# A change to a kernel

A Trainium2 kernel in raw Bass. Each change is traced through the code before it is run; then its result is given, and at the end why.

## The inputs

From the reference program:

~~~python
kernel_name = 'mk_decoder_postln_d1_seqx_r2_d645f7'
~~~

The reference program's inputs, by name, type and shape:

~~~text
x: float32 [32, 100, 512]
ctx_1024: float32 [32, 722, 512]
L0_attn_Wq: float32 [512, 512]
L0_attn_Wk: float32 [512, 512]
L0_attn_Wv: float32 [512, 512]
L0_attn_Wo: float32 [512, 512]
L0_attn_bo: float32 [512]
L0_attn_w: float32 [16]
L0_attn_v: float32 [16]
L0_xattn_Wq: float32 [512, 512]
L0_xattn_bq: float32 [512]
L0_xattn_Wk: float32 [512, 512]
L0_xattn_bk: float32 [512]
L0_xattn_Wv: float32 [512, 512]
L0_xattn_bv: float32 [512]
L0_xattn_Wo: float32 [512, 512]
L0_xattn_bo: float32 [512]
L0_ffn_w_gate: int32 [1536, 512]
L0_ffn_w_up: int32 [1536, 512]
L0_ffn_w_down: int32 [512, 1536]
~~~

## The kernel

This version passes the check below. Parts that the changes do not touch are left out, as marked.

~~~python
from contextlib import ExitStack
import math
import concourse.bass as bass
from concourse import mybir
B, T, S, D, H = 32, 100, 722, 512, 16
ROW = 768
HD = D // H
F = 1536
P = 128
KD = D // P
KF = F // P
N = B * T
# ... lines 13 to 15 left out
HALF = GT // 2
HALF_P = P // 2
QUADS = H // 4
# ... lines 19 to 32 left out
def wait(eng, sem, value):
    if isinstance(value, int) and value <= 0:
        return
    eng.wait_ge(sem, value)
# ... lines 37 to 41 left out
def col(base, width):
    return slice(base, base + width) if isinstance(base, int) else bass.ds(base, width)
def products(pe, out, terms, chunks, lhs, rhs):
    last = None
# ... lines 46 to 60 left out
    def load(sp, which=every):
# ... lines 62 to 78 left out
def phase_self_attention(nc, sem, passed, xT, wq, wk, wv, w, v, v_d, rows_d, o_d, x, bo, bq, x1_d, cq_d, raws, cross_w,
# ... lines 80 to 89 left out
    HH = H // 2
    BLOCKS = P // 32
# ... lines 92 to 98 left out
    with ExitStack() as ctx, ExitStack() as of_attention, ExitStack() as of_units, ExitStack() as of_outputs:
# ... lines 100 to 125 left out
        turned = sb("turned", [P, BLOCKS, H, 32])
        pT = [wv_raw[:, :, :].rearrange("p k n -> p (k n)").rearrange("p (a h r) -> p a h r", a=BLOCKS, r=32),
              sb("pT", [P, BLOCKS, H, 32])]
        neg_max = sb("neg_max", [T, 2, H])
        rowsum, inv = sb("rowsum", [T, 2, HH]), sb("inv", [T, 2, HH])
        oo = [sb(f"o{i}", [P, QUADS, T]) for i in range(2)]
        qk = [sb(n, [P, KD, RING * HALF + EXTRA]) for n in "qk"]
        late_turned = nc.alloc_sbuf_tensor_at("A_late_turned", [P, BLOCKS, H, 32], F32, offset=nc.sbuf_base)
        ps_s = ctx.enter_context(nc.psum_tensor("A_ps_s", [P, 4, 512], F32))
# ... lines 135 to 149 left out
        s_done, rel_done, max_done = (sem("A_" + n) for n in ("s_done", "rel_done", "max_done"))
        exp_done, inv_done, norm_done = (sem("A_" + n) for n in ("exp_done", "inv_done", "norm_done"))
        turn_done, pv_done, o_done = (sem("A_" + n) for n in ("turn_done", "pv_done", "o_done"))
# ... lines 153 to 163 left out
        def slot(s, i):
            first, last = units_before(s), units_before(s + 1)
# ... lines 166 to 228 left out
        with nc.Block() as block:
# ... lines 230 to 394 left out
            def _(pool):
# ... lines 396 to 414 left out
                def copy_diagonal(b, splits):
# ... lines 416 to 419 left out
                    for a in range(BLOCKS):
                        rows = slice(32 * a, 32 * (a + 1))
# ... lines 422 to 493 left out
            def _(act):
                def high_w(n, k):
# ... lines 496 to 500 left out
                    raw = (staging[1], wv_raw)[n - 1]
# ... lines 502 to 524 left out
                def exps(b, half):
                    act.wait_ge(max_done, 2 * b + half + 1)
                    wait(act, inv_done, 2 * (b - 1) + half + 1)
                    for i in range(HH):
                        h = HH * half + i
                        head = e[b % 2][0:T, h, 0:T]
                        act.activation(head, head, ACT.Exp, bias=neg_max[:, b % 2, h:h + 1],
                                       accum_out=rowsum[:, half, i:i + 1]).then_inc(exp_done, 1)
                def take_result(b):
                    act.wait_ge(pv_done, b + 1)
                    wait(act, o_stored[b % 2], 16 * (b // 2))
                    act.activation(oo[b % 2][:, :, :], ps_o[:, :].rearrange("p (m t) -> p m t", m=QUADS)[:, :, 0:T],
                                   ACT.Copy).then_inc(o_done, 1)
# ... lines 538 to 609 left out
            def _(dve):
                def low_w(n):
                    for k in range(KD):
# ... lines 613 to 619 left out
                        raw = (staging[1], wv_raw)[n - 1]
# ... lines 621 to 639 left out
                def scale(b):
# ... lines 641 to 652 left out
                def invert_sums(b, half):
                    dve.wait_ge(exp_done, H * b + HH * (half + 1))
                    wait(dve, norm_done, 2 * (b - 1) + half + 1)
                    dve.reciprocal(inv[:, half, :], rowsum[:, half, :]).then_inc(inv_done, 1)
                def turn_blocks(b, half):
                    dve.wait_ge(norm_done, 2 * b + half + 1)
                    wait(dve, moved, 16 * MOVES * (turned_last_by(b) + 1))
                    wait(dve, diag_done, BLOCKS * (turned_last_by(b) + 1))
                    if b == TWO_FROM:
                        dve.wait_ge(unit_done, UNITS * (NG - 1))
                    dve.transpose(own_turned(b)[:, :, HH * half:HH * (half + 1), :].rearrange("p j h r -> p h j r"),
                                  e[b % 2][:, HH * half:HH * (half + 1), :].rearrange("p h (j r) -> p h j r", r=32))\
                       .then_inc(turn_done, 1)
# ... lines 666 to 671 left out
                def normalise(n):
                    dve.wait_ge(rstd_done, n + 1)
                    if n == 0:
                        dve.wait_ge(pv_done, B - 1)
                    if n >= TT and n % TT == 0:
                        dve.wait_ge(x1_stored, 16 * (n // TT))
                    dve.tensor_scalar(x1[:, n % TT, :], r[n % 2][:, :], mv[n % 2][:, 0:1], rstd[n % 2][:, 0:1],
                                      ALU.subtract, ALU.mult).then_inc(x1_done, 1)
                def norm_tile(g, i):
# ... lines 681 to 685 left out
                    dve.tensor_tensor(r[s][:, :], ps_y[s][:, :], xb[:, i, :], ALU.add).then_inc(r_done, 1)
# ... lines 687 to 691 left out
                    dve.tensor_scalar(var_eps[s][:, :], mv[s][:, 1:2], EPS, None, ALU.add).then_inc(eps_done, 1)
# ... lines 693 to 715 left out
                def scale_q(g):
                    for u in range(QU):
# ... lines 718 to 721 left out
                        dve.tensor_scalar(qo[:, u // 2, u % 2 * HALF:(u % 2 + 1) * HALF], ps_q[u % 4][:, 0:HALF],
                                          bq_c[:, u // 2:u // 2 + 1], ISQ, ALU.add, ALU.mult).then_inc(qf_done, 1)
# ... lines 724 to 786 left out
            def _(pe):
# ... lines 788 to 809 left out
                def scores(b):
# ... lines 811 to 813 left out
                    for m in range(QUADS):
                        for j in range(4):
                            r = slice(HD * j, HD * (j + 1))
                            last = pe.matmul(ps_s[0:T, j, m * T:(m + 1) * T], qk[0][r, m, first:first + T], qk[1][r, m, first:first + T],
                                             start=True, stop=True, tile_position=(HD * j, 0))
                    last.then_inc(s_done, 1)
                def weighted_sum(b):
                    pe.wait_ge(v_loaded[b % 3], 16 * (b // 3 + 1))
                    wait(pe, o_done, b)
                    pe.wait_ge(moved, 16 * MOVES * (b + 1))
                    pe.wait_ge(diag_done, BLOCKS * (b + 1))
                    for bank in range(QUADS):
                        for m in range(4):
                            c = (4 * m + bank) * HD
                            last = pe.matmul(ps_o[HD * m:HD * (m + 1), bank * P:(bank + 1) * P], vs[b % 3][:, c:c + HD],
                                             pT[b % 2][0:T, :, 4 * bank + m, :], start=True, stop=True, tile_position=(0, HD * m))
                    last.then_inc(pv_done, 1)
# ... lines 831 to 837 left out
                def transpose_x1(g, i):
# ... lines 839 to 841 left out
                    for k in range(KD):
                        last = pe.transpose(ps_tx[n % 2][:, k * P:(k + 1) * P], x1[:, i, k * P:(k + 1) * P],
                                            ident[:, :])
                    last.then_inc(tx_done, 1)
# ... lines 846 to 880 left out
                for g in range(NG):
# ... lines 882 to 886 left out
                    if g == 0:
                        pe.wait_ge(w_low_c, 2 * KD)
                        pe.wait_ge(o_done, B)
                    project_q(g)
    return cross, ident, minus_half, *largest, ctx0, q_stored, (w_loaded[1:], first_loaded, wq_loaded)
def phase_cross_and_feed_forward(nc, sem, passed, ctxT, cq_d, held, bk, bv, o_d, x1_d, wo, bo, w_gate, w_up, w_down, biggest, out):
    ST = -(-S // P)
    LAST = S - (ST - 1) * P
# ... lines 895 to 900 left out
    PAIRS = H // 2
    KU = 2 * QUADS
    BLOCKS = P // 32
    QB = T // BLOCKS
    RUN = ST * 32
    FOURS = (B - 2) // 4
    FOURTH_V_STEP = (5, 7, 8, 9, 11)
# ... lines 908 to 910 left out
    STEPS = PAIRS * B
    SUM_AFTER = 6
    V_STEP = (5, 6, 7, 9, 10, 11)
    PIECE_STEP = (6, 7, 10, 11)
    FIRST = -4
    MAIN = STEPS - 4
    TAIL = MAIN // 2 - 2
    SLOTS = 4
    USED_ONCE = 16
    RESULT_AT = {1: QUADS * B - 2, 5: QUADS * B - 1}
# ... lines 921 to 923 left out
    with ExitStack() as ctx:
        W, ident, minus_half, biggest1, biggest_all, inexact, ctx0, q_stored, (wo_loaded, first_loaded, q_loaded) = held
# ... lines 926 to 945 left out
        craw = [inputs(f"D_craw{i}", [P, S]) for i in range(2)]
        tails_raw = inputs("D_tails_raw", [P, 2, 3 * P])
# ... lines 948 to 954 stand in the diff
        turned = [rest(f"D_turned{i}", [P, BLOCKS, 4, RUN]) for i in range(2)]
# ... lines 956 to 963 stand in the diff
        bo_b = even("E_bo_b", [P, D])
# ... lines 965 to 991 left out
        with ExitStack() as of_attention:
            ps_s = of_attention.enter_context(nc.psum_tensor("D_ps_s", [P, 4 * PARTS * BANK_HALF], F32))
# ... lines 994 to 1006 left out
        q_high, q_low = sem("D_q_high"), sem("D_q_low")
        u_done, k_high, k_low, v_done = sem("D_u_done"), sem("D_k_high"), sem("D_k_low"), sem("D_v_done")
# ... lines 1009 to 1018 stand in the diff
            return 16 * BLOCKS * BLOCKS * (quad // QUADS + 1)
# ... lines 1020 to 1027 left out
        def values_taken(b, n=None):
            taken = sum(ST + shares(a) - is_fourth(a) for a in range(b))
            return taken + (0 if n is None else n + 1 + (shares(b) and n == ST - 1))
        unit_at, sum_at, piece_at, queries_at, tail_at = {}, {}, {}, {}, {}
# ... lines 1032 to 1034 left out
        for b in range(B):
            for u in range(KU):
                unit_at.setdefault(PAIRS * b + u - KEYS_AHEAD, []).append(("k", b, u))
            for i in range(ST - is_fourth(b)):
                step = FOURTH_V_STEP[i] if is_fourth(b) else V_STEP[i]
# ... lines 1040 to 1046 left out
        every_step = range(FIRST, STEPS + SUM_AFTER)
        units_of_pair = {s: sorted(unit_at.get(s, []) + unit_at.get(s + 1, [])) for s in every_step if s % 2 == 0}
        turn, unit_count, before = {}, {}, []
        for s in every_step:
            for item in ([("o", sum_at[s], 0)] if sum_at.get(s, TAIL) < TAIL else []) + units_of_pair.get(s, []):
                turn[item] = len(before)
                before.append(item)
                if item[0] != "o":
                    unit_count[item] = len(unit_count) + 1
        def bank(*item):
            return ps_p[0] if item[0] == "o" and item[1] >= TAIL else ps_p[turn[item] % 2]
        def wait_bank(pe, *item):
# ... lines 1059 to 1065 stand in the diff
            kind, b, n = before[turn[item] - 2]
            if kind == "k":
                pe.wait_ge(k_low, KU * b + n + 1)
# ... lines 1069 to 1075 stand in the diff
        all_max, flagged = sem("E_all_max"), sem("E_flagged")
        bo_loaded = sem("E_bo_loaded")
# ... lines 1078 to 1116 left out
        with nc.Block() as block:
            @block.sync
            def _(sp):
                c_rows = ctxT.rearrange("b (k p) t -> b p k t", p=P)
                o_rows = o_d.rearrange("(m p) t -> p m t", p=P)
                q_rows = cq_d.rearrange("(m p) t -> p m t", p=P)
# ... lines 1123 to 1125 left out
                def load_tails(q, k):
# ... lines 1127 to 1129 left out
                    sp.dma_start(shared[:, :, 0:LAST], c_rows[4 * q + 2:4 * q + 5, :, k, FULL:S].rearrange("b p t -> p b t"))\
# ... lines 1131 to 1134 left out
                    sp.dma_start(shared[:, 2, P - THIRD:P - THIRD + LAST - 2 * THIRD], c_rows[4 * q + 5, :, k, FULL + 2 * THIRD:S])\
                      .then_inc(t_loaded[k % 2], 16)
# ... lines 1137 to 1150 stand in the diff
                            sp.dma_start(pT[quad % 2][32 * j:32 * (j + 1), a, :, :],
                                         turned[quad % 2][32 * a:32 * (a + 1), j, :, :]).then_inc(moved_sem(quad), 16)
                eo_rows = o_d.rearrange("(k p) t -> p k t", p=P)
                def load_o(g):
                    if later(g):
                        sp.wait_ge(o_low, split_before(g))
                    sp.dma_start(oraw[:, :, :], eo_rows[:, :, col(g * GT, GT)]).then_inc(o_loaded, 16)
# ... lines 1158 to 1187 left out
                sp.dma_start(bk_c[:, :], bk).then_inc(b_loaded, 16)
                sp.dma_start(bv_c[:, :], bv).then_inc(b_loaded, 16)
# ... lines 1190 to 1213 stand in the diff
                    if b % 4 == 1 and b // 4 < FOURS:
                        load_tails(b // 4, 3)
# ... lines 1216 to 1218 left out
                        load_wo(0)
                    if b % 4 == 3 and (b + 1) // 4 < FOURS:
# ... lines 1221 to 1232 stand in the diff
                        load_first_outputs(1)
                last = QUADS * B - 1
                move(last - 4)
                sp.dma_start(bo_b[:, :], bo.rearrange("(a n) -> a n", a=1).broadcast_to([P, D])).then_inc(bo_loaded, 16)
                def load_first_x1(i):
                    sp.dma_start(first_x1[i], x1_d[col(i * P, P), :])\
                      .then_inc(x1_loaded[i % 2] if i < TT - 1 else x1_last_loaded, 16)
                for i in range(TT - 1):
                    load_first_x1(i)
                move(last - 3)
                store(B - 2)
                move(last - 2)
# ... lines 1245 to 1248 left out
                move(last - 1)
# ... lines 1250 to 1252 left out
                move(last)
# ... lines 1254 to 1270 left out
                    store_out(NG - 1, i)
                sp.wait_ge(out_stored[0], 16 * ((TT + 1) // 2) * NG)
# ... lines 1273 to 1288 stand in the diff
                    pool.tensor_tensor(low, raw, high.bitcast(F32), ALU.subtract).then_inc(q_low, 1)
                def split_piece(b, k):
# ... lines 1291 to 1293 left out
                    pool.tensor_copy(cs[b % 2][0][:, k, 0:S], craw[k % 2][:, :]).then_inc(c_high, 1)
                    pool.wait_ge(c_high, KD * b + k + 1)
                    pool.tensor_tensor(cs[b % 2][1][:, k, 0:S], craw[k % 2][:, :],
                                       cs[b % 2][0][:, k, 0:S].bitcast(F32), ALU.subtract).then_inc(c_low, 1)
# ... lines 1298 to 1307 left out
                last = QUADS * B - 1
                def add_bias(g, i):
# ... lines 1310 to 1315 left out
                    rows = x1_rows(g, i)
                    pool.tensor_tensor(rows, rows, bo_b[:, :], ALU.add).then_inc(x1b_done, 1)
                def rstd_of(name, n):
                    pool.wait_ge(eps_done[name], n + 1)
                    wait(pool, normed[name], n)
                    pool.tensor_tensor(rstd[name][:, :], var_eps[name][:, :], minus_half[:, :], ALU.pow)\
                        .then_inc(rstd_done[name], 1)
                def low_h(g):
                    for u in range(HU):
# ... lines 1325 to 1330 stand in the diff
                        pool.wait_ge(h_done, n + 1)
                        cols = slice(h * HALF, (h + 1) * HALF)
# ... lines 1333 to 1338 left out
                def body(g):
                    low_h(g)
                    for i in range(TT):
                        add_bias(g + 1, i)
                        rstd_of("b", TT * g + i)
                        rstd_of("a", TT * (g + 1) + i)
                pool.memset(tails_raw[:, :, :], 0.0).then_inc(t_clear, 1)
                pool.wait_ge(q_stored, 64 * NG)
                for i in range(2):
                    pool.memset(fourth[i][:, :], 0.0).then_inc(consts, 1)
                    pool.memset(e[i][:, :, S:ST * P], 0.0).then_inc(consts, 1)
# ... lines 1350 to 1353 left out
                pool.wait_ge(all_max, 1)
# ... lines 1355 to 1362 stand in the diff
                        split_piece(b, k)
                    for q, k, low in tail_at.get(s, []):
                        split_tails(q, k, low)
                    if s >= MAIN - 2:
                        for k in range(2 * (s - MAIN + 2), min(2 * (s - MAIN + 2) + 2, KD - 1)):
                            low_of(acts, acts_raw, o_high, k, o_low)
# ... lines 1369 to 1383 stand in the diff
                low_h(NG - 1)
                for i in range(TT):
                    rstd_of("b", TT * (NG - 1) + i)
            @block.scalar
            def _(act):
                def take_keys(b, u):
# ... lines 1390 to 1392 left out
                    act.activation(ks[0][:, m % 2, first:end], bank("k", b, u)[:, 0:end - first], ACT.Identity,
                                   bias=bk_c[:, m:m + 1]).then_inc(k_high, 1)
                def take_values(b, i):
                    rows = P if i < ST - 1 else LAST
                    act.wait_ge(u_done, unit_count["v", b, i])
                    if i == 0:
                        wait(act, pv_done, QUADS * (b - 1))
                    act.activation(vs[b % 2][0:rows, i, :], bank("v", b, i)[0:rows, 0:D], ACT.Copy).then_inc(v_done, 1)
                    if shares(b) and i == ST - 1:
                        q, j = of_four(b)
                        first = THIRD * j
                        size = min(THIRD, LAST - first)
# ... lines 1405 to 1425 stand in the diff
                act.sem_inc(c_high, KD)
# ... lines 1427 to 1429 left out
                def take_units(kind, s):
# ... lines 1431 to 1455 stand in the diff
                        act.wait_ge(gu_done, HU * g)
                    for i in range(TT):
                        cols = slice(i * P, (i + 1) * P)
                        act.activation(acts[0][:, :, cols], oraw[:, :, cols], ACT.Copy).then_inc(o_high, 1)
                def high_x2(g, i):
                    act.wait_ge(t_done, TT * g + i + 1)
                    act.activation(acts[0][:, :, i * P:(i + 1) * P],
                                   ps_t[i % 2][:, :].rearrange("p (k c) -> p k c", k=KD), ACT.Copy)\
                       .then_inc(th_done, 1)
                def silu_and_high(g, convert):
                    def high(u):
                        c, h = unit(u)
                        if not later(g) and u == 0:
# ... lines 1469 to 1474 stand in the diff
                    for u in range(HU):
# ... lines 1476 to 1478 left out
                        act.activation(gated[u % 2][:, :], ps_g[u % 2][:, 0:HALF], ACT.Silu, scale=FSCALE)\
# ... lines 1480 to 1487 left out
                    high(HU - 1)
# ... lines 1489 to 1511 stand in the diff
                            n = 2 * (s - MAIN + 5) + k
                            if n < KD:
                                high_of(wos, wo_raw, wo_loaded[n // 2], n, wo_high)
# ... lines 1515 to 1525 stand in the diff
                        act.activation(tile[n][:, :], w_int[n][:, :], ACT.Copy).then_inc(int_done, 1)
                    def body(g):
                        silu_and_high(g, convert)
# ... lines 1529 to 1544 stand in the diff
                with act.If(act.value_load(inexact[0:1, 0:1], min_val=0, max_val=1) == 0):
# ... lines 1546 to 1549 left out
            def _(dve):
                def maximum(n):
                    dve.wait_ge(s_done, n // 4 + 1)
# ... lines 1553 to 1577 stand in the diff
                dve.wait_ge(b_loaded, 32)
# ... lines 1579 to 1581 left out
                def low_keys(s):
                    for kind, b, u in unit_at.get(s, []):
                        if kind == "k":
                            m, (first, end) = u // 2, HALVES[u % 2]
                            dve.wait_ge(k_high, KU * b + u + 1)
                            dve.scalar_tensor_tensor(ks[1][:, m % 2, first:end], bank("k", b, u)[:, 0:end - first],
                                                     bk_c[:, m:m + 1], ks[0][:, m % 2, first:end].bitcast(F32),
                                                     ALU.add, ALU.subtract).then_inc(k_low, 1)
# ... lines 1590 to 1611 stand in the diff
                    dve.wait_ge(sum_done[name], n + 1)
# ... lines 1613 to 1616 left out
                    dve.tensor_scalar(var_eps[name][:, :], mv[name][:, 1:2], EPS, None, ALU.add)\
                       .then_inc(eps_done[name], 1)
                def normalise(name, n, dst):
                    dve.wait_ge(rstd_done[name], n + 1)
                    dve.tensor_scalar(dst, r[name][:, :], mv[name][:, 0:1], rstd[name][:, 0:1],
                                      ALU.subtract, ALU.mult).then_inc(normed[name], 1)
                def second_sum(g, i):
                    n = TT * g + i
                    dve.wait_ge(y_done, n + 1)
                    dve.wait_ge(x1b_done, n + 1)
                    add_and_stats("a", n, lambda dst: dve.tensor_tensor(dst, outputs_of(g, i), x1_rows(g, i), ALU.add))
# ... lines 1628 to 1650 left out
                def gate(g):
                    for u in range(HU):
# ... lines 1653 to 1655 left out
                        dve.scalar_tensor_tensor(gated[u % 2][:, :], ps_u[u % 2][:, 0:HALF], FSCALE, gated[u % 2][:, :],
                                                 ALU.mult, ALU.mult).then_inc(h_done, 1)
# ... lines 1658 to 1664 stand in the diff
                    for i in range(TT):
                        third_sum(g, i)
                        second_sum(g + 1, i)
# ... lines 1668 to 1675 left out
                def last_first_low():
                    dve.wait_ge(o_high, KD)
                    dve.tensor_tensor(acts[1][:, KD - 1, :], acts_raw[:, KD - 1, :], acts[0][:, KD - 1, :].bitcast(F32),
# ... lines 1679 to 1720 stand in the diff
                second_sum(0, 4)
# ... lines 1722 to 1729 left out
            def _(pe):
                def keys_unit(b, u):
                    m, (first, end) = u // 2, HALVES[u % 2]
                    wait_bank(pe, "k", b, u)
                    products(pe, bank("k", b, u)[:, 0:end - first], SPLIT, KD,
                             lambda a, k: W[0][a][:, k, m * P:(m + 1) * P],
                             lambda a, k: cs[b % 2][a][:, k, first:end]).then_inc(u_done, 1)
                def values_unit(b, i):
                    rows = P if i < ST - 1 else LAST
# ... lines 1739 to 1751 left out
                def scores(quad):
# ... lines 1753 to 1755 left out
                    pe.wait_ge(q_low, quad + 1)
                    pe.wait_ge(k_low, KU * b + 2 * m + 2)
                    wait(pe, exp_done, 4 * quad)
                    def part(a, passed_by=()):
                        first, end = a * PART, min(a * PART + PART, S)
                        for n, (q, k) in enumerate(SPLIT):
                            for j in range(4):
                                rows = slice(HD * j, HD * (j + 1))
                                last = pe.matmul(of_head[:, j, a, 0:end - first],
# ... lines 1765 to 1767 left out
                                if n == len(SPLIT) - 1 and j in passed_by:
                                    last.then_inc(left_bank, 1)
# ... lines 1770 to 1774 left out
                def weighted_sum(quad):
# ... lines 1776 to 1781 left out
                    for i in range(ST):
                        values = fourth[of_four(b)[0] % 2] if is_fourth(b) and i == ST - 1 else vs[b % 2][:, i, :]
                        for j in range(4):
                            c = m * P + j * HD
                            last = pe.matmul(out[HD * j:HD * (j + 1), 0:T], values[:, c:c + HD],
                                             pT[quad % 2][:, :, j, 32 * i:32 * i + QB],
                                             start=(i == 0), stop=(i == ST - 1), tile_position=(0, HD * j))
                    last.then_inc(pv_done, 1)
                last = QUADS * B - 1
                def project_o(g, i):
# ... lines 1792 to 1794 left out
                    elif i == 0:
                        pe.wait_ge(o_low, KD)
# ... lines 1797 to 1803 stand in the diff
                        wait(pe, sum_done["a"], n)
                    products(pe, outputs_of(g, i), SPLIT, KD, lambda a, k: acts[a][:, k, i * P:(i + 1) * P],
                             lambda a, k: wos[a][:, k, :]).then_inc(y_done, 1)
                def transpose_x2(g, i):
# ... lines 1808 to 1810 left out
                    for k in range(KD):
                        last = pe.transpose(ps_t[i % 2][:, k * P:(k + 1) * P], x2[:, i, k * P:(k + 1) * P],
                                            ident[:, :])
                    last.then_inc(t_done, 1)
                def feed_forward(w, view):
                    both = ((0, 0), (0, 1))
                    def gate_and_up(g):
                        for u in range(HU):
                            n, (c, h) = HU * g + u, unit(u)
                            if not later(g):
                                pe.wait_ge(exp_done, 2 * STEPS)
# ... lines 1822 to 1829 left out
                            for ps, which in ((ps_g, 0), (ps_u, 1)):
                                last = products(pe, ps[u % 2][:, 0:HALF], both, KD,
                                                lambda a, k: place(w, 2 * (c // 3) + which)[:, k, c % 3 * P:(c % 3 + 1) * P],
                                                lambda a, k: view(acts[a][:, k, h * HALF:(h + 1) * HALF]))
                            last.then_inc(gu_done, 1)
                            if u == 1:
                                transpose_x2(g, TT - 1)
                            if not later(g) and u in RESULT_AT:
                                weighted_sum(RESULT_AT[u])
                    def down(g, i, out=ps_d):
# ... lines 1840 to 1846 stand in the diff
                            pe.wait_ge(hl_done, HU * (g + 1))
                        if out is ps_y:
# ... lines 1849 to 1860 left out
                    pe.wait_ge(exp_done, 2 * STEPS - 2)
# ... lines 1862 to 1895 left out
        def sem(name):
            return ctx.enter_context(nc.semaphore(name))
# ... lines 1898 to 1911 left out
def kernel(x, ctx_1024, L0_attn_Wq, L0_attn_Wk, L0_attn_Wv, L0_attn_Wo, L0_attn_bo, L0_attn_w, L0_attn_v,
# ... lines 1913 to 1917 left out
    def columns(bias):
# ... lines 1919 to 1941 left out
~~~

## The check

Each version is built for the chip and then run in the instruction-level simulator with its race detector on. The run must end, and the outputs must be finite and agree with the reference within bounds. A version can fail by a data race, a semaphore race, a deadlock, NaN or inf, wrong values, a read of memory that it has not written, or a refusal by the build. The simulator fills memory that was never written with NaN and refuses most reads of bytes that still belong to an earlier tile.

## Change 1, to the kernel above

~~~diff
--- before.py
+++ after.py
@@ -948,7 +948,8 @@
         rest = Region(rest_at, nc.sbuf_usable_end)
         both_keys = rest("D_keys", [P, 4, S], F32R)
         ks = [both_keys[:, 2 * part:2 * part + 2, :] for part in range(2)]
-        qraw = rest("D_qraw", [P, QUADS, T])
+        qraw = rest("D_qraw", [P, 2, T])
+        sums = rest("D_turned_sums", [P, 2 * T])[:, 0:BLOCKS * 32].rearrange("p (j q) -> p j q", j=BLOCKS)
         qs = Split(rest, "D_queries", [P, 2, BLOCKS, 32])
         vs = [rest("D_values0", [P, ST, D]), None]
         e = [rest(f"D_e{i}", [P, 2, ST * P]) for i in range(2)]
@@ -956,8 +957,8 @@
         vs[1] = rest("D_values1", [P, ST, D])
         pT = [rest(f"D_pT{i}", [P, BLOCKS, 4, RUN]) for i in range(2)]
         oo = [rest(f"D_o{i}", [P, QUADS, T]) for i in range(2)]
-        columns = rest("D_columns", [P, 5, 4])
-        bk_c, bv_c, neg_max, rowsum, inv = (columns[:, n, :] for n in range(5))
+        columns = rest("D_columns", [P, 4, 4])
+        bk_c, bv_c, neg_max, rowsum = (columns[:, n, :] for n in range(4))
         even = Region(even_at, odd_at)
         acts = Split(even, "E_acts", [P, KD, GT])
         acts_raw = Region(even.at - 4 * KD * GT, even.at)("E_acts_raw", [P, KD, GT])
@@ -1009,10 +1010,13 @@
         s_done, max_done, exp_done = sem("D_s_done"), sem("D_max_done"), sem("D_exp_done")
         left_bank = sem("D_left_bank")
         inv_done, turn_done = sem("D_inv_done"), sem("D_turn_done")
-        norm_done = [sem("D_norm_done0"), sem("D_norm_done1")]
+        sums_turned, scaled = sem("D_sums_turned"), sem("D_scaled")
         moved = [sem(f"D_moved{m}") for m in range(QUADS)]
         pv_done, o_done = sem("D_pv_done"), sem("D_o_done")
         stored = [sem("D_stored0"), sem("D_stored1")]
+        GAP = 5
+        def inverse_of(tile):
+            return tile[:, :, 0, 0:GAP * 32].rearrange("p a (t c) -> p a t c", c=32)[:, :, :, QB:QB + GAP]
         def parts_of(n):
             return of_head[:, n % 4, :, 0:PART]
         def moved_count(quad):
@@ -1059,7 +1063,7 @@
             if item[0] == "o" and item[1] >= TAIL:
                 pe.wait_ge(k_low, KU * B)
                 pe.wait_ge(v_done, values_taken(B))
-                pe.wait_ge(o_done, item[1])
+                pe.wait_ge(scaled, item[1])
                 return
             if turn[item] < 2:
                 return
@@ -1069,7 +1073,7 @@
             elif kind == "v":
                 pe.wait_ge(v_done, values_taken(b, n))
             else:
-                pe.wait_ge(o_done, b + 1)
+                pe.wait_ge(scaled, b + 1)
         wo_high, wo_low = sem("E_wo_high"), sem("E_wo_low")
         int_loaded = [sem(f"E_int_loaded{i}") for i in range(SLOTS)]
         int_done = sem("E_int_done")
@@ -1137,14 +1141,15 @@
                 def load_q(quad):
                     b, m = quad // QUADS, quad % QUADS
                     if b < B:
-                        wait(sp, q_low, quad - QUADS + 1)
-                        sp.dma_start(qraw[:, m, :], q_rows[:, m, col(b * T, T)]).then_inc(q_loaded[m], 16)
+                        wait(sp, q_low, quad - 1)
+                        sp.dma_start(qraw[:, quad % 2, :], q_rows[:, m, col(b * T, T)]).then_inc(q_loaded[quad % 2], 16)
                 def store(b):
                     sp.wait_ge(o_done, QUADS * (b + 1))
                     sp.dma_start(o_rows[:, :, col(b * T, T)], oo[b % 2][:, :, :]).then_inc(stored[b % 2], 16)
                 def move(quad):
                     sp.wait_ge(turn_done, 4 * quad + 4)
-                    wait(sp, pv_done, quad - 1)
+                    sp.wait_ge(inv_done, quad + 1)
+                    wait(sp, scaled, quad - 1)
                     for d in range(1, BLOCKS):
                         for a in (0, 2, 1, 3):
                             j = (a + d) % BLOCKS
@@ -1190,24 +1195,24 @@
                 load_ctx(1, 0)
                 load_ctx(1, 1)
                 sp.wait_ge(q_stored, 64 * NG)
-                for m in range(QUADS):
-                    load_q(m)
+                load_q(0)
+                load_q(1)
                 load_ctx(1, 2)
                 load_ctx(1, 3)
                 sp.wait_ge(t_clear, 1)
                 load_tails(0, 0)
                 load_tails(0, 1)
-                load_q(QUADS)
-                load_q(QUADS + 1)
+                load_q(2)
                 for b in range(B - 1):
                     if b > 0:
                         move(QUADS * b - 1)
-                        load_q(QUADS * b + 5)
+                    load_q(QUADS * b + 3)
+                    if b > 0:
                         load_ctx(b + 1, 3)
                     if b % 4 == 1 and b // 4 < FOURS:
                         load_tails(b // 4, 2)
                     move(QUADS * b)
-                    load_q(QUADS * b + 6)
+                    load_q(QUADS * b + 4)
                     if b + 2 < B:
                         load_ctx(b + 2, 0)
                         load_ctx(b + 2, 1)
@@ -1221,12 +1226,12 @@
                         load_tails((b + 1) // 4, 0)
                         load_tails((b + 1) // 4, 1)
                     move(QUADS * b + 1)
-                    load_q(QUADS * b + 7)
+                    load_q(QUADS * b + 5)
                     if b + 2 == B:
                         load_wo(1)
                         load_first_outputs(0)
                     move(QUADS * b + 2)
-                    load_q(QUADS * b + 8)
+                    load_q(QUADS * b + 6)
                     if b + 2 < B:
                         load_ctx(b + 2, 2)
                     if b + 2 == B:
@@ -1273,16 +1278,15 @@
                 sp.wait_ge(out_stored[1], 16 * (TT // 2) * NG)
             @block.gpsimd
             def _(pool):
-                def normalise_first(s):
-                    pool.wait_ge(inv_done, 2 * s + 1)
-                    head = e[s % 2][:, 0, 0:S]
-                    pool.tensor_scalar(head, head, inv[:, 2 * (s % 2):2 * (s % 2) + 1], None, ALU.mult)\
-                        .then_inc(norm_done[0], 1)
+                def add_values_bias(quad):
+                    b, m = quad // QUADS, quad % QUADS
+                    pool.wait_ge(scaled, quad + 1)
+                    rows = oo[b % 2][:, m, :]
+                    pool.tensor_scalar(rows, rows, bv_c[:, m:m + 1], None, ALU.add).then_inc(o_done, 1)
                 def block_queries(quad):
-                    b, m = quad // QUADS, quad % QUADS
-                    pool.wait_ge(q_loaded[m], USED_ONCE + 16 * (b + 1))
+                    pool.wait_ge(q_loaded[quad % 2], USED_ONCE + 16 * (quad // 2 + 1))
                     wait(pool, s_done, quad - 1)
-                    raw = qraw[:, m, :].rearrange("p (a q) -> p a q", a=BLOCKS)
+                    raw = qraw[:, quad % 2, :].rearrange("p (a q) -> p a q", a=BLOCKS)
                     high, low = (qs[part][:, quad % 2, :, 0:QB] for part in range(2))
                     pool.tensor_copy(high, raw).then_inc(q_high, 1)
                     pool.wait_ge(q_high, quad + 1)
@@ -1325,6 +1329,7 @@
                         n, (c, h) = HU * g + u, unit(u)
                         if not later(g) and u == 0:
                             pool.wait_ge(turn_done, 2 * STEPS)
+                            pool.wait_ge(inv_done, QUADS * B)
                         if not later(g) and u in TURNED_FREE:
                             pool.wait_ge(pv_done, TURNED_FREE[u] + 1)
                         pool.wait_ge(hh_done, n + 1)
@@ -1355,8 +1360,8 @@
                 pool.partition_all_reduce(biggest_all[:, :], biggest1[:, :], P, bass.bass_isa.ReduceOp.max)\
                     .then_inc(all_max, 1)
                 for s in range(-PAIRS, MAIN):
-                    if s >= 0:
-                        normalise_first(s)
+                    if s in sum_at:
+                        add_values_bias(sum_at[s])
                     if s in queries_at:
                         block_queries(queries_at[s])
                     for b, k in piece_at.get(s, []):
@@ -1369,15 +1374,11 @@
                 pool.wait_ge(bo_loaded, 16)
                 for i in range(3):
                     add_bias(0, i)
-                normalise_first(MAIN)
+                add_values_bias(last - 4)
                 rstd_of("a", 0)
-                normalise_first(MAIN + 1)
                 add_bias(0, 3)
-                rstd_of("a", 1)
-                normalise_first(STEPS - 2)
-                rstd_of("a", 2)
-                normalise_first(STEPS - 1)
-                rstd_of("a", 3)
+                for i in range(1, 4):
+                    rstd_of("a", i)
                 add_bias(0, 4)
                 rstd_of("a", 4)
                 groups(pool, body)
@@ -1405,21 +1406,17 @@
                         act.activation(fourth[q % 2][first:first + size, :],
                                        bank("v", b, i)[P - THIRD:P - THIRD + size, 0:D], ACT.Copy).then_inc(v_done, 1)
                 def exps(n):
-                    act.wait_ge(max_done, 2 * (n // 2) + 2)
+                    act.wait_ge(max_done, n + 1)
                     wait(act, turn_done, 2 * (n // 2) - 2)
+                    wait(act, sums_turned, n // 4)
                     act.activation(e[n // 2 % 2][:, n % 2, 0:PARTS * PART].rearrange("p (a c) -> p a c", a=PARTS),
                                    parts_of(n), ACT.Exp, bias=neg_max[:, n % 4:n % 4 + 1],
                                    accum_out=rowsum[:, n % 4:n % 4 + 1]).then_inc(exp_done, 1)
-                def normalise_second(s):
-                    act.wait_ge(inv_done, 2 * s + 2)
-                    head = e[s % 2][:, 1, 0:S]
-                    act.activation(head, head, ACT.Copy, scale=inv[:, 2 * (s % 2) + 1:2 * (s % 2) + 2])\
-                       .then_inc(norm_done[1], 1)
-                def move_diagonal(s):
-                    quad = s // 2 - 1
+                def move_diagonal(quad):
                     act.wait_ge(turn_done, 4 * quad + 4)
-                    wait(act, pv_done, quad - 1)
-                    for a in ((0, 2), (1, 3))[s % 2]:
+                    act.wait_ge(inv_done, quad + 1)
+                    wait(act, scaled, quad - 1)
+                    for a in (0, 2, 1, 3):
                         rows = slice(32 * a, 32 * (a + 1))
                         act.dma_start(pT[quad % 2][rows, a, :, :], turned[quad % 2][rows, a, :, :])\
                            .then_inc(moved_sem(quad), 16)
@@ -1431,25 +1428,19 @@
                     for which, b, n in unit_at.get(s, []):
                         if which == kind:
                             (take_keys if kind == "k" else take_values)(b, n)
-                def step(s):
-                    if s >= STEPS:
-                        move_diagonal(s)
-                        return
-                    if s % 2 == 0:
-                        take_units("v", s - 1)
-                    else:
-                        take_units("k", s)
+                def quad_at(s):
                     if s >= 0:
                         exps(2 * s)
                         exps(2 * s + 1)
-                    if s % 2 == 0:
-                        take_units("k", s)
+                        exps(2 * s + 2)
+                    take_units("k", s)
                     if s >= 0:
-                        normalise_second(s)
-                    if s % 2 == 1:
-                        take_units("v", s - 1)
+                        exps(2 * s + 3)
+                    take_units("k", s + 1)
                     if s > 1:
-                        move_diagonal(s)
+                        move_diagonal(s // 2 - 1)
+                    take_units("v", s)
+                    take_units("v", s + 1)
                 def high_o(g):
                     act.wait_ge(o_loaded, 16 * g)
                     if later(g):
@@ -1469,6 +1460,7 @@
                             act.wait_ge(s_done, QUADS * B)
                             act.wait_ge(pv_done, QUADS * (B - 1))
                             act.wait_ge(turn_done, 2 * STEPS)
+                            act.wait_ge(inv_done, QUADS * B)
                         act.wait_ge(h_done, HU * g + u + 1)
                         act.activation(hs[0][:, c, h * HALF:(h + 1) * HALF], gated[u % 2][:, :], ACT.Copy)\
                            .then_inc(hh_done, 1)
@@ -1489,23 +1481,6 @@
                 def high_of(target, source, sem_loaded, k, sem_high):
                     act.wait_ge(sem_loaded, USED_ONCE + 16)
                     act.activation(target[0][:, k, :], source[:, k, :], ACT.Copy).then_inc(sem_high, 1)
-                def pair_of_steps(s):
-                    take_units("v", s - 1)
-                    if s >= 0:
-                        exps(2 * s)
-                        exps(2 * s + 1)
-                    take_units("k", s)
-                    if s >= 0:
-                        exps(2 * s + 2)
-                        exps(2 * s + 3)
-                    take_units("k", s + 1)
-                    if s >= 0:
-                        normalise_second(s)
-                        normalise_second(s + 1)
-                    take_units("v", s)
-                    if s > 1:
-                        move_diagonal(s)
-                        move_diagonal(s + 1)
                 def first_highs(s):
                     if MAIN - 6 < s < MAIN - 1:
                         for k in range(2):
@@ -1515,11 +1490,10 @@
                             else:
                                 high_of(acts, acts_raw, first_loaded[(n - KD) // 2], n - KD, o_high)
                 for s in range(FIRST, MAIN, 2):
-                    pair_of_steps(s)
+                    quad_at(s)
                     first_highs(s)
                     first_highs(s + 1)
-                step(MAIN)
-                step(MAIN + 1)
+                quad_at(MAIN)
                 def with_weights(tile):
                     def convert(n):
                         act.wait_ge(int_loaded[n % SLOTS], 16 * (n // SLOTS) + 16)
@@ -1529,16 +1503,14 @@
                         high_o(g + 1)
                         for i in range(TT - 1):
                             high_x2(g + 1, i)
-                    step(STEPS - 2)
+                    quad_at(STEPS - 2)
                     high_x2(0, 0)
-                    step(STEPS - 1)
                     convert(0)
                     high_x2(0, 1)
                     convert(1)
                     for i in range(2, TT - 1):
                         high_x2(0, i)
-                    step(STEPS)
-                    step(STEPS + 1)
+                    move_diagonal(QUADS * B - 1)
                     groups(act, body)
                     silu_and_high(NG - 1, convert)
                 act.wait_ge(flagged, 1)
@@ -1553,25 +1525,38 @@
                     wait(dve, exp_done, n - 3)
                     dve.tensor_reduce(neg_max[:, n % 4:n % 4 + 1], parts_of(n), AX.XY, ALU.max, negate=True)\
                        .then_inc(max_done, 1)
-                def inverse(n):
-                    dve.wait_ge(exp_done, n + 1)
-                    wait(dve, norm_done[n % 2], n // 2 - 1)
-                    dve.reciprocal(inv[:, n % 4:n % 4 + 1], rowsum[:, n % 4:n % 4 + 1]).then_inc(inv_done, 1)
                 def turn_blocks(s, h):
                     quad = s // 2
-                    dve.wait_ge(norm_done[h], s + 1)
+                    dve.wait_ge(exp_done, 2 * s + h + 1)
                     if quad > 1:
                         dve.wait_ge(moved_sem(quad - 2), moved_count(quad - 2))
                     dve.transpose(turned[quad % 2][:, :, 2 * (s % 2) + h, :].rearrange("p j (t r) -> p t j r", r=32),
                                   e[s % 2][:, h, :].rearrange("p (t j r) -> p t j r", j=BLOCKS, r=32))\
                        .then_inc(turn_done, 1)
+                def turn_sums(quad):
+                    dve.wait_ge(exp_done, 4 * quad + 4)
+                    wait(dve, inv_done, quad)
+                    dve.transpose(sums, rowsum.unsqueeze(2).broadcast_to([P, BLOCKS, 32])).then_inc(sums_turned, 1)
+                def inverses(quad):
+                    dve.wait_ge(sums_turned, quad + 1)
+                    dve.wait_ge(turn_done, 4 * quad + 1)
+                    dve.reciprocal(inverse_of(turned[quad % 2]),
+                                   sums[:, :, 0:QB].rearrange("p j (t c) -> p j t c", c=GAP)).then_inc(inv_done, 1)
                 def take_result(quad):
                     b, m = quad // QUADS, quad % QUADS
                     dve.wait_ge(pv_done, quad + 1)
                     if m == 0:
                         wait(dve, stored[b % 2], 16 * (b // 2))
-                    dve.tensor_scalar(oo[b % 2][:, m, :], bank("o", quad, 0)[:, 0:T], bv_c[:, m:m + 1], None, ALU.add)\
-                       .then_inc(o_done, 1)
+                    dve.tensor_tensor(oo[b % 2][:, m, :].rearrange("p (a t c) -> p a t c", a=BLOCKS, c=GAP),
+                                      bank("o", quad, 0)[:, 0:T].rearrange("p (a t c) -> p a t c", a=BLOCKS, c=GAP),
+                                      inverse_of(pT[quad % 2]), ALU.mult).then_inc(scaled, 1)
+                def take_biased(quad):
+                    take_result(quad)
+                    m = quad % QUADS
+                    dve.wait_ge(scaled, quad + 1)
+                    dve.wait_ge(o_done, quad)
+                    rows = oo[quad // QUADS % 2][:, m, :]
+                    dve.tensor_scalar(rows, rows, bv_c[:, m:m + 1], None, ALU.add).then_inc(o_done, 1)
                 dve.sem_inc(c_low, KD)
                 dve.tensor_reduce(biggest1[:, :], biggest[:, :], AX.X, ALU.max).then_inc(all_max, 1)
                 dve.memset(of_head[:, :, PARTS - 1, S - (PARTS - 1) * PART:PART], FAR).then_inc(consts, 1)
@@ -1590,22 +1575,21 @@
                 def maxima(s):
                     maximum(2 * s)
                     maximum(2 * s + 1)
-                def rest_of_step(s):
+                def quad_at(s, first_sum=None):
+                    maxima(s)
                     if s in sum_at:
                         take_result(sum_at[s])
-                    for h in range(2):
-                        if MAIN < s <= STEPS:
-                            turn_blocks(s - 1, h)
-                        if s < STEPS:
-                            inverse(2 * s + h)
-                def step(s):
-                    if s < STEPS:
-                        maxima(s)
-                    if s % 2 == 1:
-                        low_keys(s)
-                    rest_of_step(s)
-                    if s % 2 == 0:
-                        low_keys(s)
+                    maxima(s + 1)
+                    turn_blocks(s, 0)
+                    low_keys(s)
+                    turn_blocks(s, 1)
+                    low_keys(s + 1)
+                    turn_blocks(s + 1, 0)
+                    turn_sums(s // 2)
+                    if first_sum is not None:
+                        second_sum(0, first_sum)
+                    turn_blocks(s + 1, 1)
+                    inverses(s // 2)
                 def add_and_stats(name, n, add):
                     wait(dve, normed[name], n)
                     add(r[name][:, :]).then_inc(sum_done[name], 1)
@@ -1658,7 +1642,7 @@
                         if u == 1:
                             low_x2(g, TT - 1)
                         if not later(g) and u in RESULT_AT:
-                            take_result(RESULT_AT[u])
+                            take_biased(RESULT_AT[u])
                 def body(g):
                     gate(g)
                     low_o(g + 1)
@@ -1679,42 +1663,30 @@
                                       ALU.subtract).then_inc(o_low, 1)
                 for s in range(FIRST, 0):
                     low_keys(s)
-                def pair_of_steps(s):
-                    maxima(s)
-                    if s in sum_at:
-                        take_result(sum_at[s])
-                    maxima(s + 1)
-                    inverse(2 * s)
-                    inverse(2 * s + 1)
-                    low_keys(s)
+                for s in range(0, MAIN, 2):
+                    quad_at(s)
                     if s >= MAIN - 4:
                         for k in range(2):
                             low_wo(s - MAIN + 4 + k)
-                    inverse(2 * s + 2)
-                    inverse(2 * s + 3)
-                    turn_blocks(s, 0)
-                    low_keys(s + 1)
-                    turn_blocks(s, 1)
-                    turn_blocks(s + 1, 0)
-                    turn_blocks(s + 1, 1)
-                for s in range(0, MAIN, 2):
-                    pair_of_steps(s)
                 last_first_low()
-                step(MAIN)
-                maxima(MAIN + 1)
-                low_keys(MAIN + 1)
-                second_sum(0, 0)
-                rest_of_step(MAIN + 1)
+                quad_at(MAIN, first_sum=0)
                 normalise("a", 0, x2[:, 0, :])
                 second_sum(0, 1)
-                step(STEPS - 2)
+                maxima(STEPS - 2)
+                take_biased(sum_at[STEPS - 2])
+                maxima(STEPS - 1)
                 normalise("a", 1, x2[:, 1, :])
+                turn_blocks(STEPS - 2, 0)
+                turn_blocks(STEPS - 2, 1)
                 second_sum(0, 2)
+                turn_blocks(STEPS - 1, 0)
+                turn_sums(QUADS * B - 1)
+                turn_blocks(STEPS - 1, 1)
+                inverses(QUADS * B - 1)
                 low_x2(0, 0)
-                step(STEPS - 1)
                 normalise("a", 2, x2[:, 2, :])
                 second_sum(0, 3)
-                step(STEPS)
+                take_biased(sum_at[STEPS])
                 normalise("a", 3, x2[:, 3, :])
                 low_x2(0, 1)
                 low_x2(0, 2)
@@ -1797,7 +1769,7 @@
                         pe.wait_ge(wo_low, KD)
                         pe.wait_ge(k_low, KU * B)
                         pe.wait_ge(v_done, values_taken(B))
-                        pe.wait_ge(o_done, TAIL)
+                        pe.wait_ge(scaled, TAIL)
                     if first_last(g, i):
                         pe.wait_ge(exp_done, 2 * STEPS)
                     else:
@@ -1840,7 +1812,7 @@
                         n = TT * g + i
                         if not later(g) and i == 0:
                             pe.wait_ge(int_done, PIECES)
-                            pe.wait_ge(o_done, QUADS * B)
+                            pe.wait_ge(scaled, QUADS * B)
                         if i == 0:
                             pe.wait_ge(hl_done, HU * (g + 1) - 3)
                         if i == 2:
~~~

### Trace

1. Hunks in order.
- Buffers: `qraw` shrinks to [P, 2, T]. `sums` appears. `inv` leaves `columns`, now [P, 4, 4].
- Semaphores: `norm_done` goes; `sums_turned` and `scaled` come. `inverse_of(tile)` names columns 25..29 of the first five 32-column runs of head 0.
- `wait_bank`: `o_done` becomes `scaled`, twice.
- Sync: `load_q` uses `quad % 2`; `move` waits on `inv_done` and `scaled`; the `load_q` calls are renumbered.
- Pool: `normalise_first` goes; `add_values_bias` comes; `block_queries` uses the two-slot `qraw`; `low_h` gains an `inv_done` wait.
- Scalar: `exps` waits on `max_done, n + 1` and `sums_turned`; `normalise_second` goes; `move_diagonal` takes a quad; `quad_at` replaces the step functions.
- Vector: `turn_blocks` waits on `exp_done`; `turn_sums`, `inverses` and `take_biased` are new; `take_result` multiplies; the order is new.
- Tensor: three waits move from `o_done` to `scaled`.

2. Constants. QUADS = 4, PAIRS = 8, STEPS = 256, MAIN = 252, TAIL = 124, B = 32, so quads run 0..127. S = 722, ST = 6, RUN = 192, QB = 25. From `RESULT_AT` (126 and 127) and `add_values_bias(last - 4)` (123) next to `quad_at(MAIN)`, `sum_at[252]` = 123, `sum_at[254]` = 124 and `sum_at[256]` = 125.

3. Does the inverse reach the right lanes? `turn_sums` transposes 32x32 blocks of the broadcast `rowsum`, so `sums[32a+r, j, q]` is the sum of head j, query q of block a, for every r. `inverses` writes it to `turned[32a+r, j, 0, 32t+25+c]` with q = 5t+c. The moves copy `turned[32a.., j]` to `pT[32j.., a]`. `take_result` reads `pT[32j+d, a, 0, ...]` against output lane 32j+d, column 25a+5t+c. The head and the query agree. The matmul reads only `32 * i:32 * i + QB`, so columns 25..29 do not enter the product. The values are right.

4. Operands. `take_result` has one PSUM input (`bank("o", ...)`) and one SBUF input, which the Trainium skill's PSUM page allows for VectorE. The pool's bias add touches only `oo` and `bv_c`, both in SBUF. Each view has three free dimensions at most.

5. Reuse of `rowsum`, `e`, `turned` and `pT`. `exps(4q)` waits `sums_turned >= q`, so `turn_sums(q-1)` has read `rowsum`. It also waits `turn_done >= 4q-2`, the last turn of step 2q-2, which used that `e` slot. `inverses` waits `turn_done >= 4q+1`, head 0's turn, before overwriting its gap columns. `move(quad)` waits `inv_done >= quad+1`, and `scaled >= quad-1` covers the reader of `pT` two quads back. These four close.

6. `o_done` now has two incrementers. Pool raises it for quads 0..123. DVE's `take_biased(124)` starts its increment only after `dve.wait_ge(o_done, quad)`, that is 124, so pool's increments are all in before it. `store` needs 4(b+1). Its values stay ordered.

7. `exps` now waits `max_done, n + 1` instead of both maxima of its pair. Can ACT and DVE meet in one bank? `ps_s` holds 4 * PARTS * BANK_HALF words; PARTS and BANK_HALF are left out. If the scores fill six banks with half-bank parts, two heads must share a bank. `maximum(1)` would then read a bank that `exps(0)` also reads, with nothing ordering the two. The skill counts reads against reads as collisions. Under a head-major layout, however, head 1 would touch the shared bank in its first part and head 0 in its last. The overlap in time is therefore doubtful, and the layout line is not printed. This is a possible fault, not a settled one.

8. The query loads. `load_q(quad)` waits `q_low >= quad-1`, so the slot's previous quad has been split. The pool waits `q_loaded[quad % 2] >= 16 + 16 * (quad // 2 + 1)`; each load adds 16, and the leading 16 is the earlier use. Which quads are issued?
- Before the loop: 0, 1, 2.
- b = 0: `load_q(QUADS * b + 3)` = 3, then 4, 5, 6.
- b = 1: 7, 8, 9, 10, a continuous sequence.
- b = 15: 63, 64, 65, 66.
- The loop is `for b in range(B - 1)`, so the last b is 30: 123, 124, 125, 126.

Is 127 loaded afterwards? After the loop come `last = QUADS * B - 1`, `move(last - 4)` and the bias load, with no `load_q` printed.

9. Could an unprinted line after the loop issue it? The old numbering ended at b = 30 with 4b+5 .. 4b+8 = 125, 126, 127, 128, and `if b < B` dropped 128. The old loop therefore already loaded 127. A left-out line is unchanged by the diff, so one that loaded 127 would have been a second load in the passing version. The diff adds no load after the loop. Loop indices fell by two while the loop's end stayed, so exactly one real load, quad 127, is lost.

10. Consequence. Odd quads 1..125 make 63 loads, so `q_loaded[1]` ends at 16 + 63 * 16 = 1024. `block_queries(127)` waits 16 + 16 * 64 = 1040, which never arrives. The pool stops there and `q_low` stays at 127. PE's `scores(127)` has `pe.wait_ge(q_low, quad + 1)`, which is 128, so that call can never pass its wait. `maximum` for quad 127 waits `s_done >= 128`, ACT's `exps(508)` waits on `max_done`, and sync's `move(last)` on `turn_done`, so none of these can run. No engine's progress can bring the missing 16.

11. Other order, briefly. `second_sum(0, 0)` inside `quad_at(MAIN)` needs `scaled >= 124`, raised by `take_result(123)` earlier in the same call, and `k_low`, raised by the `low_keys` calls before it. ACT's `move_diagonal(125)` needs `inv_done >= 126` from DVE's previous quad. No cycle shows here.

12. Weighing. The missing load of quad 127 is independent of schedule and leaves a wait at 1040 against 1024. The shared-bank reads in step 7 come earlier in the run but rest on an unprinted layout and on overlap in time. The forecast is a hang near the last quad, with a bank conflict as the lesser possibility.

Verdict before the run: it deadlocks (chance of passing: 4 in 100).

### Result

The version failed with a data race.

~~~text
PsumBankConflict: PSUM bank conflict (core 0): Activation READ(D_ps_s) and the earlier DVE READ(D_ps_s) both use PSUM bank 1, partitions 0-31, and nothing orders them: the earlier instruction is DVE instruction #483 and engine Activation is only synchronized with DVE instructions through #482.
Prior Instruction I-18105 : DVE TensorReduce wait:S[D_s_done]>=1 out=[dt.float32@D_columns_7906_set+9:[[16, 128], [1, 1]]] in=[dt.float32@D_ps_s_set+768:[[3072, 128], [256, 3], [1, 242]]] op=AluOpType.max axis=AxisListType.XY negate=True  update:S[D_max_done]++1
Current Instruction I-12903 : ACT Activation wait:S[D_max_done]>=1 out=[dt.float32@D_e0_7897_set:[[1536, 128], [1, 726]], dt.float32@D_columns_7906_set+12:[[16, 128], [1, 1]]] in=[dt.float32@D_ps_s_set:[[3072, 128], [256, 3], [1, 242]], dt.float32@D_columns_7906_set+8:[[16, 128], [1, 1]], 1, 0] func=ActivationFunctionType.Exp  update:S[D_exp_done]++1
~~~

## Trying a fix

Step 7's doubtful fault is real: head 1 starts at word 768, so `maximum(1)` (DVE #483) shares bank 1 with `exps(0)`, which waits only `max_done` >= 1 (#482). Both maxima must precede either exponential. Steps 8 to 10's lost quad 127 needs its load after `move(last - 4)`.

~~~diff
--- before.py
+++ after.py
@@ -1239,4 +1239,5 @@
                 last = QUADS * B - 1
                 move(last - 4)
+                load_q(last)
                 sp.dma_start(bo_b[:, :], bo.rearrange("(a n) -> a n", a=1).broadcast_to([P, D])).then_inc(bo_loaded, 16)
                 def load_first_x1(i):
@@ -1407,5 +1408,5 @@
                                        bank("v", b, i)[P - THIRD:P - THIRD + size, 0:D], ACT.Copy).then_inc(v_done, 1)
                 def exps(n):
-                    act.wait_ge(max_done, n + 1)
+                    act.wait_ge(max_done, 2 * (n // 2) + 2)
                     wait(act, turn_done, 2 * (n // 2) - 2)
                     wait(act, sums_turned, n // 4)
~~~

Heads 0 and 1 fill words 0 to 1535, three whole banks, and heads 2 and 3 the next three, so waiting for the pair separates the readers. DVE issues both maxima together, so no cycle arises. The added load brings `q_loaded[1]` to 1040 and needs only `q_low` >= 126, following the loop's own spacing. The remaining risk is a hidden reuse of `pT` in the feed-forward part, since `take_result` now reads it after `pv_done`. Chance of passing: 77 in 100.

The patched version passed the check.

The pass bears out the restored pair wait; the patched version was not run on a chip. The wait cures the conflict and gives up the overlap of `exps(0)` with `maximum(1)`, and likewise for each pair of heads, while the rest of the change stands. The added `load_q(last)` was tested only with it, so no run shows its need alone; the recount of the printed loads does, with step 9's inference that no left-out line after the loop loads quad 127.

## Why change 1 failed

The rule is that two engines' reads of one PSUM bank and partition range must be ordered; the checker enforces it, and the Trainium skill's PSUM page counts reads against reads too. Before the change, `2 * (n // 2) + 2` held each exponential until both heads of its pair had their maxima.

On a chip the skill says a same-time read raises an error and mostly returns wrong data. Here DVE reads bank 1 first and ACT reads it last, so whether the reads overlap is unclear, and not run.

The trace in hindsight. Step 7 found the pair, the shared bank and the missing order, then discounted it: "The overlap in time is therefore doubtful". The check asks for an order, not an overlap, so step 12 wrongly ranked it below the hang.

The layout was also more open to reckoning than step 7 allowed. `4 * PARTS * BANK_HALF`, `parts_of` indexing the head before the part, and S = 722 point to three half-bank parts per head. The removed wait covered exactly the pair of heads that shares a bank.

Steps 8 to 10 recount correctly, and the patched version supplies the load of quad 127. The hang itself was never seen, because the conflict stopped the failing run at the first quad. Step 1 has a miscount that changes nothing: it says three Tensor waits move from `o_done` to `scaled`, but besides the two in `wait_bank` the diff moves only two, in `project_o` and `down`.

To carry over. When a wait that covered several pieces of a PSUM tensor is narrowed to one, work out whether the pieces share a bank on the same partitions. If they do, see that waits order the two engines' accesses to that bank, reads included, even where their timing seems to keep them apart.
